# A change to a kernel

A Trainium2 kernel in raw Bass. Each change is traced through the code before it is run; then its result is given, and at the end why.

## The inputs

The reference program's inputs, by name, type and shape:

~~~text
L0_attn_x: float32 [4, 512, 256]
L0_attn_pre_norm_w: float32 [256]
L0_attn_w_a: float32 [256, 256]
L0_attn_w_i: float32 [256, 256]
L0_attn_w_v: float32 [256, 256]
L0_attn_out_proj_w: float32 [256, 256]
L0_attn_decay_bias: float32 [256]
L0_attn_ffn_norm_w: float32 [256]
L0_attn_w_gate_up: float32 [256, 2048]
L0_attn_w_down: float32 [1024, 256]
L0_ffn_w_router: float32 [256, 8]
L0_ffn_w_fc: float32 [8, 256, 256]
L0_ffn_w_proj: float32 [8, 256, 256]
~~~

## The kernel

This version passes the check below. Parts that the changes do not touch are left out, as marked.

~~~python
import concourse.bass as bass
from concourse import mybir
from contextlib import ExitStack
ALU = mybir.AluOpType
ACT = mybir.ActivationFunctionType
F32 = mybir.dt.float32
F32R = mybir.dt.float32r
F16 = mybir.dt.float16
BF16 = mybir.dt.bfloat16
I32 = mybir.dt.int32
U32 = mybir.dt.uint32
AX = mybir.AxisListType
# ... lines 13 to 19 left out
KB = 1024
class Chain:
    def __init__(self, eng, sem):
        self.eng, self.sem, self.n = eng, sem, 0
    def step(self, ins):
        ins.then_inc(self.sem, 1)
        self.n += 1
        self.eng.wait_ge(self.sem, self.n)
def recurrent_moe_block(nc, x, pre_norm_w, w_a, w_i, w_v, out_proj_w, decay_bias, ffn_norm_w,
                        w_gate_up, w_down, w_router, w_fc, w_proj, out):
    B, S, D = x.shape
# ... lines 31 to 49 left out
    with ExitStack() as ctx:
        def sem(name):
            return ctx.enter_context(nc.semaphore(name))
# ... lines 53 to 70 left out
        before, ones_bf = put("before", [P, P], BF16), put("ones_bf", [P, P], BF16)
# ... lines 72 to 90 left out
        def halves(name, shape, hi, lo):
            return put(name + "_hi", shape, F32R, hi), put(name + "_lo", shape, F32R, lo), put(name + "_raw", shape, F32, lo)
# ... lines 93 to 113 left out
        gu = [put(f"gu{u}", [P, S], F32, gu_at + 2 * KB * u) for u in range(2)]
# ... lines 115 to 156 left out
        aT = [(small(f"aT{u}_hi", [P, K, P], F32R), small(f"aT{u}_lo", [P, K, P], F32R)) for u in range(2)]
        yb = [small(f"yb{u}", [P, D]) for u in range(YB)]
        assert over[0] <= moe_at + 20 * KB - 256
        h2 = [h2_first] + [put("h2", [P, J, D], F32, cum_at)] * (B - 1)
        junk = [junk_first] + [put("junk", [P, J, D], BF16, cum_at)] * (B - 1)
        ps = ctx.enter_context(nc.psum_tensor("ps", [P, 8, 512], F32))
# ... lines 163 to 169 stand in the diff
        xh_stored = [sem(f"xh_stored{b}") for b in range(B)]
        xT_done, hT_hi, hT_split, xhT_copied = sem("xT_done"), sem("hT_hi"), sem("hT_split"), sem("xhT_copied")
        logit_done, logit_copied = sem("logit_done"), sem("logit_copied")
        q2_ready, q_ready = sem("q2_ready"), sem("q_ready")
        zero_row, zero_stored = sem("zero_row"), sem("zero_stored")
        x_copied = sem("x_copied")
        aiv_done, a_ready, ig_ready, iv_ready = sem("aiv_done"), sem("a_ready"), sem("ig_ready"), sem("iv_ready")
        square_ready, sqrt_ready, signal_ready, rec_ready = (sem("square_ready"), sem("sqrt_ready"),
                                                             sem("signal_ready"), sem("rec_ready"))
        o_done, x1_done, ssq_ready, rn2_ready = sem("o_done"), sem("x1_done"), sem("ssq_ready"), sem("rn2_ready")
        h2_ready, h2T_done, h2T_hi, h2T_split = sem("h2_ready"), sem("h2T_done"), sem("h2T_hi"), sem("h2T_split")
        gap_ready, prob_ready, w_tok_ready, w_tok_stored = (sem("gap_ready"), sem("prob_ready"), sem("w_tok_ready"),
                                                            sem("w_tok_stored"))
        both_ready, count_done, count_taken = sem("both_ready"), sem("count_done"), sem("count_taken")
        block_ready, lane_ready = sem("block_ready"), sem("lane_ready")
        slots_done, routed, experts_ready = sem("slots_done"), sem("routed"), sem("experts_ready")
        g_done, u_done, sg_ready, gu_ready = sem("g_done"), sem("u_done"), sem("sg_ready"), sem("gu_ready")
        gu_hi, gu_split, down_done, down_added = sem("gu_hi"), sem("gu_split"), sem("down_done"), sem("down_added")
        acc_added = [sem(f"acc_added{b}") for b in range(B)]
        xg_loaded = [sem(f"xg_loaded{u}") for u in range(XG)]
        t1_done, xg_hi, xg_split = sem("t1_done"), sem("xg_hi"), sem("xg_split")
        fc_done, relu_done, act_ready = sem("fc_done"), sem("relu_done"), sem("act_ready")
        t2_done, a_hi, a_split = sem("t2_done"), sem("a_hi"), sem("a_split")
        pj_done, p_ready, y_ready = sem("pj_done"), sem("p_ready"), sem("y_ready")
        y_added = [sem(f"y_added{u}") for u in range(2)]
        out_ready, out_stored = sem("out_ready"), sem("out_stored")
        def rows(w):
            return w.rearrange("(k p) n -> p k n", p=P)
        pieces = []
        for n, w in enumerate((w_a, w_i, w_v)):
            pieces.append((rows(w), [h[:, :, n * D:(n + 1) * D] for h in Waiv]))
        for side in range(2):
            for n in (0, FF):
                col = side * 512 + n
                pieces.append((rows(w_gate_up)[:, :, col:col + 512], [h[:, :, col:col + 512] for h in Wgu]))
            pieces.append((w_down[side * 4 * P:(side + 1) * 4 * P].rearrange("(m p) n -> p m n", p=P),
                           [h[:, 4 * side:4 * side + 4, :] for h in Wd]))
        FFN_FIRST, FFN_ALL = 6, len(pieces)
        for w, halved in ((w_fc, Wfc), (w_proj, Wpj)):
            for e in (0, 2, 4, 6):
                pieces.append((w[e:e + 2].rearrange("e (k p) n -> p (e k) n", p=P),
                               [h[:, e:e + 2].rearrange("p e k n -> p (e k) n") for h in halved]))
# ... lines 212 to 217 stand in the diff
        def rec_bank(b, n):
            return 2 + (6 * b + n) % 5
        def rec_taken(b, n):
            return (a_ready, ig_ready, iv_ready)[n // 2], K * b + n % 2 + 1
        FIRST = 8
        LAST = 24
# ... lines 224 to 228 left out
        def first_block(d):
            return sum((3 if e == LAST else 2) + (e in PROJECT) + (e in TURN) for e in range(FIRST, d))
# ... lines 231 to 237 left out
        def gu_bank(d):
            if d < FIRST:
                return 2 * ((d + 1) % 2)
            return 0 if d <= LAST else 2 * ((d - LAST) % 2)
        def gu_bank_before(d):
            for e in range(d - 1, -1, -1):
                if gu_bank(e) == gu_bank(d):
# ... lines 245 to 249 left out
        def _(sp):
            def load_x(b):
                sp.dma_start(X[b][:, :, :], x_t[b]).then_inc(x_loaded[b], 16)
            def load_piece(n):
                sp.dma_start(pieces[n][1][2], pieces[n][0]).then_inc(w_loaded[n], 16)
# ... lines 255 to 261 left out
            for n in range(3, FFN_FIRST):
                load_piece(n)
            sp.dma_start(Wo[:, :, :], rows(out_proj_w)).then_inc(wo_loaded, 16)
            for n in range(FFN_FIRST, UNDER_SCAN):
# ... lines 266 to 279 left out
            for n in range(UNDER_ROUTING, ALL):
# ... lines 281 to 290 left out
        def _(pe):
            def product(dst, lhs, rhs, start, stop, group=False):
                return nc.tensor.matmul(dst, lhs, rhs, start=start, stop=stop, skip_group_check=group)
            def keep_clock(n, bank):
                for _ in range(n):
                    nc.tensor.matmul(ps[:, bank, 0:P], ones_bf[:, :], before[:, :], start=True, stop=True)
            def transpose_tokens(src, bank, done):
                for k in range(K):
                    for j in range(J):
                        last = nc.tensor.transpose(ps[:, bank + k, j * P:(j + 1) * P],
# ... lines 301 to 307 left out
            def logits(c):
# ... lines 309 to 311 left out
                for j in range(J):
                    t = J * c + j
                    for k in range(K):
                        last = nc.tensor.matmul(ps[:, LOGIT, t * E:(t + 1) * E], xhT[c % 2][:, k, j * P:(j + 1) * P],
                                                Wr[:, k, :], start=k == 0, stop=k == K - 1)
                last.then_inc(logit_done, 1)
            def aiv(b, n):
                what, r = n // 2, n % 2
                if n == 0:
                    pe.wait_ge(hT_split, K * (b + 1))
                    if b == 0:
                        pe.wait_ge(w_lo, 3)
                p = 6 * b + n - 5
                if p >= 0:
                    pe.wait_ge(*rec_taken(p // 6, p % 6))
                col = what * D + r * P
                for m, (l, h) in enumerate(PRODUCTS):
                    for k in range(K):
                        last = product(ps[:, rec_bank(b, n), :], Waiv[l][:, k, col:col + P], hT[b][h][:, k, :],
                                       m + k == 0, m == 2 and k == K - 1)
                last.then_inc(aiv_done, 1)
            def output_projection(b, side):
                if side == 0:
# ... lines 335 to 338 left out
                    elif b == 1:
                        pe.wait_ge(routed, 1)
                        pe.wait_ge(count_taken, 1)
                    else:
                        pe.wait_ge(*[(gu_ready, d + 1) for d in PROJECT if PROJECT[d] == b][0])
                for j in (2 * side, 2 * side + 1):
                    for k in range(K):
                        last = nc.tensor.matmul(ps[:, aside(b) + side, (j % 2) * D:(j % 2 + 1) * D],
                                                dec[b][:, k, j * P:(j + 1) * P], Wo[:, k, :], start=k == 0, stop=k == K - 1)
                last.then_inc(o_done, 1)
            def transpose_h2(b, k):
# ... lines 350 to 355 left out
                for j in range(J):
                    last = nc.tensor.transpose(ps[:, aside(b) + k, j * P:(j + 1) * P], h2[b][:, j, k * P:(k + 1) * P], ident[:, :])
                last.then_inc(h2T_done, 1)
            def count():
                pe.wait_ge(both_ready, 1)
                bothv = both[:, :, :].rearrange("p e t -> p (e t)")
                nc.tensor.matmul(ps[:, 7, 0:E * T], before[:, :], bothv, start=True, stop=True)
                nc.tensor.matmul(ps[:, 7, E * T:2 * E * T], ones_bf[:, :], bothv, start=True, stop=True).then_inc(count_done, 1)
            def slots():
                pe.wait_ge(a_ready, K * B)
                for k in range(TOP):
                    pe.wait_ge(block_ready, k + 1)
                    pe.wait_ge(lane_ready, 2 * k + 2)
                    for n in range(k * T, (k + 1) * T):
                        last = nc.tensor.matmul(ps[:, 6, 0:NB + 1], at_lane[:, n, :], id_block[:, n, :],
                                                start=n == 0, stop=n == TOP * T - 1)
                last.then_inc(slots_done, 1)
            def gate_up(d, side, part=None):
                b, m = divmod(d, M)
                if side == 0 and part in (None, 0):
# ... lines 376 to 382 stand in the diff
                        pe.wait_ge(x1_done, J * PROJECT[d - 1] + 2)
                    if d - 1 in TURN:
                        pe.wait_ge(h2T_split, K * TURN[d - 1] + 1)
                    if d == LAST + 1:
                        pe.wait_ge(a_split, NB)
# ... lines 388 to 393 stand in the diff
                        pe.wait_ge(h2T_split, K * (TURN[d - 1] + 1))
                col = side * FF + m * P
                steps = [(l, h, k) for l, h in PRODUCTS for k in range(K)]
                lo, hi = (0, len(steps)) if part is None else (3 * part, 3 * part + 3)
                for n in range(lo, hi):
                    l, h, k = steps[n]
                    last = product(ps[:, gu_bank(d) + side, :], Wgu[l][:, k, col:col + P], h2T[b % 2][h][:, k, :],
                                   n == 0, n == len(steps) - 1, part is not None)
                if hi == len(steps):
                    last.then_inc(g_done if side == 0 else u_done, 1)
            def down(d, js=range(J)):
# ... lines 405 to 410 stand in the diff
                        pe.wait_ge(iv_ready, K * B)
                for j in js:
                    for n, (l, h) in enumerate(PRODUCTS):
                        last = product(ps[:, DOWN + j // 2, (j % 2) * D:(j % 2 + 1) * D],
                                       guT[d % 2][l][:, j * P:(j + 1) * P], Wd[h][:, m, :],
                                       m == 0 and j % 2 == 0 and n == 0, m == M - 1 and n == 2, True)
# ... lines 417 to 422 left out
            aiv(0, 0)
            aiv(0, 1)
            transpose_x(1)
            aiv(0, 2)
            aiv(0, 3)
            logits(0)
            aiv(0, 4)
            aiv(0, 5)
            transpose_x(2)
            aiv(1, 0)
            logits(1)
            aiv(1, 1)
            transpose_x(3)
            logits(2)
            aiv(1, 2)
            logits(3)
            aiv(1, 3)
            output_projection(0, 0)
            output_projection(0, 1)
            aiv(1, 4)
            aiv(1, 5)
            count()
            for n in range(6):
# ... lines 446 to 456 stand in the diff
                    down(d - 1)
                if d == PROJECT_1:
                    output_projection(1, 0)
                    output_projection(1, 1)
                if d == TURN_1:
                    transpose_h2(1, 0)
# ... lines 463 to 472 left out
            def block_transpose(bank, src, done):
                for k in range(K):
                    last = nc.tensor.transpose(ps[:, bank, k * P:(k + 1) * P], src[:, k * P:(k + 1) * P], ident[:, :])
                last.then_inc(done, 1)
            def layer(bank, lhs, w, v, done):
                for n, (l, h) in enumerate(PRODUCTS):
                    for k in range(K):
                        last = product(ps[:, bank, 0:D], lhs[l][:, k, :], w[h][:, v, k, :],
                                       n + k == 0, n == 2 and k == K - 1)
                last.then_inc(done, 1)
            def expert_in(i):
                if i < NB:
                    pe.wait_ge(xg_loaded[i % XG], 16 * (i // XG + 1))
                    if i:
                        pe.wait_ge(xg_split, i)
                    else:
                        pe.wait_ge(gu_ready, FIRST - 1)
# ... lines 490 to 496 stand in the diff
                    else:
                        pe.wait_ge(count_taken, 1)
                    layer(PJ, aT[i % 2], Wpj, expert[i - 2], pj_done)
            def expert_out(i):
                if 0 <= i - 1 < NB:
                    pe.wait_ge(act_ready, i)
                    if i - 1:
                        pe.wait_ge(a_split, i - 1)
                    block_transpose(T2, act_e[(i - 1) % 2], t2_done)
                if i < NB:
                    pe.wait_ge(xg_split, i + 1)
                    if i:
# ... lines 509 to 515 stand in the diff
                    mine = blocks_of(d)
                    for v, i in enumerate(mine):
                        if i % XG == 0:
                            load_experts(i)
                        expert_in(i)
                        if v == 0:
                            gate_up(d, 0, 0)
# ... lines 523 to 552 left out
                        transpose_h2(TURN[d], 1)
            down(B * M - 1)
        @block.scalar
        def _(act):
            A = nc.scalar
            def weights_hi(n):
                if n == UNDER_SCAN:
# ... lines 560 to 566 stand in the diff
                    t = J * c + j
                    last = A.activation(X[c][:, j, :], X[c][:, j, :], ACT.Identity, scale=rn1[:, t:t + 1],
                                        bias=nb1[:, t:t + 1])
                last.then_inc(xh_ready[c], 1)
            def store_xh(c):
                act.wait_ge(xh_ready[c], 1)
                act.dma_start(xh_t[c], X[c][:, :, :]).then_inc(xh_stored[c], 16)
            def split_h(c):
# ... lines 575 to 579 left out
                for k in range(K):
                    A.activation(hT[c][0][:, k, :], ps[:, TX + k, :], ACT.Copy,
                                 scale=pre_w[:, k:k + 1]).then_inc(hT_hi, 1)
            def copy_xh(c):
# ... lines 584 to 586 left out
                A.activation(xhT[c % 2][:, :, :], ps[:, TX:TX + 2, :], ACT.Copy).then_inc(xhT_copied, 1)
            def decay(b, r):
# ... lines 589 to 591 left out
                A.activation(dec[b][:, r, :], ps[:, rec_bank(b, r), :], ACT.Sigmoid, bias=bias[:, r:r + 1]).then_inc(a_ready, 1)
            def input_gate(b, r):
                act.wait_ge(aiv_done, 6 * b + 3 + r)
                A.activation(gi[b][:, r, :], ps[:, rec_bank(b, 2 + r), :], ACT.Sigmoid).then_inc(ig_ready, 1)
            def decay_squares(b):
                for r in range(K):
                    act.wait_ge(a_ready, K * b + r + 1)
                    if b == 1:
                        act.wait_ge(rec_ready, r + 1)
                    if b >= 2:
                        act.wait_ge(aiv_done, 6 * 3)
                    A.activation(gain[b][:, r, :], dec[b][:, r, :], ACT.Square).then_inc(square_ready, 1)
            def gains(b):
                for r in range(K):
                    act.wait_ge(square_ready, K * b + r + 1)
                    A.activation(gain[b][:, r, :], gain[b][:, r, :], ACT.Sqrt, scale=-1.0,
                                 bias=one[:, 0:1]).then_inc(sqrt_ready, 1)
            def squares(b):
                for j in range(J):
                    act.wait_ge(x1_done, J * b + j + 1)
                    last = A.activation(junk[b][:, j, :], X[b][:, j, :], ACT.Square, accum_out=ssq[:, J * b + j:J * b + j + 1])
                last.then_inc(ssq_ready, 1)
            def normalise(b):
                act.wait_ge(rn2_ready, b + 1)
                for j in range(J):
                    last = A.activation(h2[b][:, j, :], X[b][:, j, :], ACT.Copy, scale=rn2[:, J * b + j:J * b + j + 1])
                last.then_inc(h2_ready, 1)
            def split_h2(b):
                if b >= 2:
                    act.wait_ge(u_done, M * (b - 1))
                for k in range(K):
                    act.wait_ge(h2T_done, K * b + k + 1)
                    A.activation(h2T[b % 2][0][:, k, :], ps[:, aside(b) + k, :], ACT.Copy,
                                 scale=ffn_w[:, k:k + 1]).then_inc(h2T_hi, 1)
            def probabilities():
                act.wait_ge(gap_ready, 1)
                for k, sign in enumerate((1.0, -1.0)):
                    A.activation(prob[:, k, :], gap[:, :], ACT.Sigmoid, scale=sign).then_inc(prob_ready, 1)
            def gate(d):
# ... lines 631 to 637 stand in the diff
                    act.wait_ge(down_done, d - 1)
                if d < 2:
                    act.wait_ge(logit_done, B)
                A.activation(guT[d % 2][0][:, :], gu[d % 2][:, :], ACT.Copy).then_inc(gu_hi, 1)
            flat = "p k n -> p (k n)"
            def block_in(i):
                act.wait_ge(t1_done, i + 1)
                if i >= 2:
                    act.wait_ge(fc_done, i - 1)
                A.activation(xgT[i % 2][0][:, :, :].rearrange(flat), ps[:, T1, 0:D], ACT.Copy).then_inc(xg_hi, 1)
            def block_y(i):
# ... lines 649 to 652 left out
                A.activation(yb[i % YB][:, :], ps[:, PJ, 0:D], ACT.Copy,
                             scale=p_slot[:, i % 4:i % 4 + 1]).then_inc(y_ready, 1)
            def block_middle(i):
# ... lines 656 to 658 left out
                A.activation(aT[i % 2][0][:, :, :].rearrange(flat), ps[:, T2, 0:D], ACT.Copy).then_inc(a_hi, 1)
            def block_relu(i):
# ... lines 661 to 663 left out
                A.activation(act_e[i % 2][:, :], ps[:, FC, 0:D], ACT.Relu).then_inc(relu_done, 1)
# ... lines 665 to 668 left out
            for n in range(3):
                weights_hi(n)
# ... lines 671 to 683 left out
            decay_squares(0)
            split_h(2)
            gains(0)
            copy_xh(2)
            store_xh(3)
            split_h(3)
            copy_xh(3)
            decay(1, 0)
            decay(1, 1)
# ... lines 693 to 746 stand in the diff
                if d <= LAST:
                    for v, i in enumerate(blocks_of(d)):
                        block_in(i)
                        if v == 0 and d > FIRST:
                            split_gu(d - 1)
                        if i >= 2:
                            block_y(i - 2)
                        if v == 0:
                            gate(d)
# ... lines 756 to 758 left out
                        if v == 0 and d - 1 in PROJECT:
                            squares(PROJECT[d - 1])
                        if v == 1 and d in TURN:
                            normalise(TURN[d])
                else:
                    if d == LAST + 1:
                        split_gu(d - 1)
# ... lines 766 to 768 left out
                    gate(d)
                    split_gu(d)
# ... lines 771 to 779 left out
        def _(dve):
            chain = Chain(dve, dve_chain)
            V = nc.vector
            def statistics(c):
# ... lines 784 to 790 left out
                V.tensor_scalar(negm[:, J * c:J * (c + 1)], mv[:, J * c:J * (c + 1), 0], -1.0, None, ALU.mult)
                V.tensor_scalar(tv[:, J * c:J * (c + 1)], mv[:, J * c:J * (c + 1), 1], 1.0 + RMS_EPS,
                                LN_EPS * RMS_EPS, ALU.mult, ALU.add).then_inc(var_ready, 1)
            def normalise_x(c):
                dve.wait_ge(rstd_ready, c + 1)
                for j in range(J):
                    t = J * c + j
                    last = V.tensor_scalar(X[c][:, j, :], X[c][:, j, :], mv[:, t, 0:1], rn1[:, t:t + 1],
                                           ALU.subtract, ALU.mult)
                last.then_inc(xh_ready[c], 1)
            def split_h(c):
                for k in range(K):
                    dve.wait_ge(hT_hi, K * c + k + 1)
                    V.scalar_tensor_tensor(out=hT[c][1][:, k, :], in0=ps[:, TX + k, :], scalar=pre_w[:, k:k + 1],
                                           in1=hT[c][0][:, k, :].bitcast(F32), op0=ALU.mult,
                                           op1=ALU.subtract).then_inc(hT_split, 1)
            def scales():
                chain.step(V.tensor_scalar(q2[:, :], mv[:, :, 1], LN_EPS, None, ALU.add))
                chain.step(V.reciprocal(qt[:, :], q2[:, :]))
                chain.step(V.tensor_tensor(qt[:, :], qt[:, :], mv[:, :, 1], ALU.mult))
                V.tensor_scalar(q2[:, :], qt[:, :], RMS_EPS, None, ALU.add).then_inc(q2_ready, 1)
            def gated_value(b, r):
                dve.wait_ge(ig_ready, K * b + r + 1)
                dve.wait_ge(aiv_done, 6 * b + 5 + r)
                V.tensor_tensor(gi[b][:, r, :], gi[b][:, r, :], ps[:, rec_bank(b, 4 + r), :], ALU.mult).then_inc(iv_ready, 1)
            def signal(b, r):
                dve.wait_ge(sqrt_ready, K * b + r + 1)
                dve.wait_ge(iv_ready, K * b + r + 1)
                V.scalar_tensor_tensor(out=gi[b][:, r, :], in0=gain[b][:, r, :], scalar=GAIN_MIN, in1=gi[b][:, r, :],
                                       op0=ALU.max, op1=ALU.mult).then_inc(signal_ready, 1)
            def cumulate(b, r):
                dve.wait_ge(square_ready, K * b + r + 1)
                dve.wait_ge(signal_ready, K * b + r + 1)
                if b >= 2:
                    dve.wait_ge(h2T_done, K * b)
                chain.step(V.tensor_scalar(dec[b][:, r, :], dec[b][:, r, :], DECAY_MIN, None, ALU.max))
                chain.step(V.tensor_tensor_scan(cum[:, r, :], restart[:, :], dec[b][:, r, :], 0.0, ALU.max, ALU.mult))
            def recur(b, r):
                chain.step(V.scalar_tensor_tensor(out=gi[b][:, r, :], in0=cum[:, r, :], scalar=1.0, in1=gi[b][:, r, :],
                                                  op0=ALU.min, op1=ALU.mult))
                V.tensor_tensor_scan(dec[b][:, r, :], dec[b][:, r, :], gi[b][:, r, :], 0.0,
                                     ALU.mult, ALU.add).then_inc(rec_ready, 1)
            def add_residual(b, side):
# ... lines 834 to 836 left out
                for j in (2 * side, 2 * side + 1):
                    V.scalar_tensor_tensor(out=X[b][:, j, :], in0=X[b][:, j, :], scalar=q[:, J * b + j:J * b + j + 1],
                                           in1=ps[:, aside(b) + side, (j % 2) * D:(j % 2 + 1) * D],
                                           op0=ALU.mult, op1=ALU.add).then_inc(x1_done, 1)
            def split_h2(b):
                for k in range(K):
                    dve.wait_ge(h2T_hi, K * b + k + 1)
                    V.scalar_tensor_tensor(out=h2T[b % 2][1][:, k, :], in0=ps[:, aside(b) + k, :], scalar=ffn_w[:, k:k + 1],
                                           in1=h2T[b % 2][0][:, k, :].bitcast(F32), op0=ALU.mult,
                                           op1=ALU.subtract).then_inc(h2T_split, 1)
            def take_logits():
                dve.wait_ge(logit_done, B)
                ins = V.tensor_copy(logit[:, :, :], ps[:, LOGIT, 0:T * E].rearrange("p (t e) -> p t e", e=E))
                ins.then_inc(logit_copied, 1)
            def top_two():
# ... lines 852 to 855 left out
                for k in range(TOP):
# ... lines 857 to 859 left out
                    chain.step(V.tensor_tensor(tmp[:, :, :], tmp[:, :, :], rank_te, ALU.mult))
# ... lines 861 to 863 left out
                    if k == 0:
                        chain.step(V.scalar_tensor_tensor(out=lg2[:, :, :], in0=mask[:, 0, :, :], scalar=LOW,
                                                          in1=logit[:, :, :], op0=ALU.mult, op1=ALU.add))
                        work = lg2
                V.tensor_tensor(both[:, :, :].rearrange("p e t -> p t e"), mask[:, 0, :, :], mask[:, 1, :, :],
                                ALU.add).then_inc(both_ready, 1)
                dve.wait_ge(q_ready, 1)
                chain.step(V.tensor_tensor(gap[:, :], best[:, 0, :], best[:, 1, :], ALU.subtract))
                V.tensor_tensor(gap[:, :], gap[:, :], q[:, :], ALU.mult).then_inc(gap_ready, 1)
            def take_counts():
                dve.wait_ge(count_done, 1)
                flat = "p e t -> p (e t)"
                before_ps, count_ps = ps[:, 7, 0:E * T], ps[:, 7, E * T:2 * E * T]
                chain.step(V.tensor_tensor_scan(upto[:, :, :].rearrange(flat), ones[:, :], count_ps, 0.0,
                                                ALU.mult, ALU.add))
                chain.step(V.tensor_tensor(upto[:, :, :].rearrange(flat), upto[:, :, :].rearrange(flat), count_ps,
                                           ALU.subtract))
                V.tensor_tensor(slot[:, :, :].rearrange(flat), upto[:, :, :].rearrange(flat), before_ps, ALU.add)
                ins = V.tensor_reduce(cnt_e[:, :], count_ps.rearrange("p (e t) -> p e t", t=T), AX.X, ALU.add)
                ins.then_inc(count_taken, 1)
            def place_tokens():
                dve.wait_ge(count_taken, 1)
                chain.step(V.tensor_scalar(cnt_i[:, :], cnt_e[:, :], float(P - 1), None, ALU.add))
                chain.step(V.tensor_scalar(nblk_i[:, :], cnt_i[:, :], 7, None, ALU.logical_shift_right))
                chain.step(V.tensor_copy(nblk[:, :], nblk_i[:, :]))
                chain.step(V.tensor_tensor_scan(blk_end[:, :], ones[:, 0:E], nblk[:, :], 0.0, ALU.mult, ALU.add))
                chain.step(V.tensor_tensor(shift[:, :], blk_end[:, :], nblk[:, :], ALU.subtract))
                chain.step(V.scalar_tensor_tensor(out=shift[:, :], in0=shift[:, :], scalar=float(P),
                                                  in1=upto[:, :, 0], op0=ALU.mult, op1=ALU.subtract))
                chain.step(V.tensor_tensor(slot[:, :, :], slot[:, :, :], shift[:, :, None].to_broadcast([P, E, T]),
                                           ALU.add))
                for k in range(TOP):
                    last = V.tensor_tensor(picked[:, k, :, :], mask[:, k, :, :],
                                           slot[:, :, :].rearrange("p e t -> p t e"), ALU.mult)
                chain.step(last)
                chain.step(V.tensor_reduce(slot_f[:, :], picked[:, :, :, :].rearrange("p k t e -> p (k t) e"),
                                           AX.X, ALU.add))
# ... lines 901 to 905 left out
            def blocks(k):
# ... lines 907 to 910 left out
                V.tensor_tensor(id_block[:, mine, :], at_block[:, mine, :],
                                token[:, :, None].to_broadcast(tb), ALU.mult).then_inc(block_ready, 1)
            def lanes(part):
                if part == 0:
                    dve.wait_ge(zero_stored, 48)
                n = TOP * T // 4
                mine = slice(part * n, (part + 1) * n)
                V.tensor_tensor(at_lane[:, mine, :], lane16[:, None, :].to_broadcast([P, n, P]),
                                lo_f[:, mine, None].to_broadcast([P, n, P]), ALU.is_equal).then_inc(lane_ready, 1)
            def experts():
# ... lines 921 to 923 left out
                chain.step(V.tensor_reduce(expert_f[:, :], past[:, :, :], AX.X, ALU.add))
                V.tensor_scalar(expert_u[:, :], expert_f[:, :], float(E - 1), None, ALU.min)
                V.tensor_scalar(one_of[:, :, 0], past[:, :, 0], -1.0, 1.0, ALU.mult, ALU.add)
                V.tensor_tensor(one_of[:, :, 1:E], past[:, :, 0:E - 1], past[:, :, 1:E],
                                ALU.subtract).then_inc(experts_ready, 1)
            def token_weights():
                dve.wait_ge(prob_ready, TOP)
                for k in range(TOP):
                    last = V.tensor_tensor(prob[:, k, :], prob[:, k, :], q2[:, :], ALU.mult)
                chain.step(last)
                te = [P, T, E]
                V.tensor_tensor(tmp[:, :, :], mask[:, 0, :, :], prob[:, 0, :, None].to_broadcast(te), ALU.mult)
                chain.step(V.tensor_tensor(lg2[:, :, :], mask[:, 1, :, :], prob[:, 1, :, None].to_broadcast(te),
                                           ALU.mult))
                V.tensor_tensor(w_tok[:, :, :], tmp[:, :, :], lg2[:, :, :], ALU.add).then_inc(w_tok_ready, 1)
            def block_list():
                dve.wait_ge(slots_done, 1)
                chain.step(V.tensor_scalar(row_of[:, :], ps[:, 6, 0:NB + 1], 0.0, lane_p[:, 0:1], ALU.is_equal,
# ... lines 942 to 957 stand in the diff
            def split_gu(d):
                dve.wait_ge(gu_hi, d + 1)
                V.tensor_tensor(guT[d % 2][1][:, :], gu[d % 2][:, :], guT[d % 2][0][:, :].bitcast(F32),
                                ALU.subtract).then_inc(gu_split, 1)
            def take_down(b):
                dve.wait_ge(h2_ready, b + 1)
                dve.wait_ge(down_done, M * (b + 1))
                for side in range(2):
                    two = X[b][:, 2 * side:2 * side + 2, :].rearrange("p j d -> p (j d)")
                    last = V.tensor_tensor(two, two, ps[:, DOWN + side, :], ALU.add)
                last.then_inc(down_added, 1)
            def add_down(b):
                dve.wait_ge(acc_added[b], 32)
                dve.wait_ge(down_done, M * (b + 1))
                for side in range(2):
                    two = X[b][:, 2 * side:2 * side + 2, :].rearrange("p j d -> p (j d)")
                    V.tensor_tensor(two, two, ps[:, DOWN + side, :], ALU.add).then_inc(out_ready, 1)
            def block_weight(i):
# ... lines 976 to 980 left out
                V.scalar_tensor_tensor(out=picks[:, i % 2, :], in0=xg[i % XG][:, D:ROW], scalar=1.0,
                                       in1=one_of[:, i, :], op0=ALU.mult, op1=ALU.mult,
                                       accum_out=p_slot[:, i % 4:i % 4 + 1]).then_inc(p_ready, 1)
            flat = "p k n -> p (k n)"
            def block_in(i):
                dve.wait_ge(xg_hi, i + 1)
                V.tensor_tensor(xgT[i % 2][1][:, :, :].rearrange(flat), ps[:, T1, 0:D],
                                xgT[i % 2][0][:, :, :].rearrange(flat).bitcast(F32), ALU.subtract).then_inc(xg_split, 1)
            def block_square(i):
                dve.wait_ge(relu_done, i + 1)
                V.tensor_tensor(act_e[i % 2][:, :], ps[:, FC, 0:D], act_e[i % 2][:, :], ALU.mult).then_inc(act_ready, 1)
            def block_middle(i):
                dve.wait_ge(a_hi, i + 1)
                V.tensor_tensor(aT[i % 2][1][:, :, :].rearrange(flat), ps[:, T2, 0:D],
                                aT[i % 2][0][:, :, :].rearrange(flat).bitcast(F32), ALU.subtract).then_inc(a_split, 1)
# ... lines 996 to 1003 left out
            V.tensor_scalar(lane_p[:, :], token[:, 0:1], float(N), None, ALU.add)
            chain.step(V.tensor_scalar(rank8[:, :], lane[:, 0:E], -1.0, float(E), ALU.mult, ALU.add))
# ... lines 1006 to 1010 left out
            gated_value(0, 0)
            gated_value(0, 1)
            split_h(2)
            signal(0, 0)
            signal(0, 1)
            cumulate(0, 0)
            recur(0, 0)
            split_h(3)
            cumulate(0, 1)
            recur(0, 1)
            take_logits()
            top_two()
            gated_value(1, 0)
            gated_value(1, 1)
            take_counts()
# ... lines 1026 to 1081 stand in the diff
                        block_in(i)
                        if v == 0 and d - 1 in PROJECT:
                            add_residual(PROJECT[d - 1], 1)
                        if v == 0:
                            split_gu(d - 1)
                        if v == 1:
                            up(d)
                        if i >= 1:
# ... lines 1090 to 1098 stand in the diff
                            recur(2, d - 9)
                        if d in (15, 16) and v == 0:
                            cumulate(3, d - 15)
                        if d in (15, 16) and v == 1:
                            recur(3, d - 15)
                else:
                    if d == LAST + 1:
                        split_gu(d - 1)
                        block_middle(NB - 1)
                    up(d)
                    split_gu(d)
# ... lines 1110 to 1124 left out
        def _(pool):
# ... lines 1126 to 1144 left out
            def root_x(c):
# ... lines 1146 to 1148 left out
                G.tensor_tensor(nb1[:, mine], rn1[:, mine], negm[:, mine], ALU.mult).then_inc(rstd_ready, 1)
            def root_q():
                pool.wait_ge(q2_ready, 1)
                G.tensor_tensor(q[:, :], q2[:, :], half[:, :], ALU.pow).then_inc(q_ready, 1)
            def root_h2(b):
                pool.wait_ge(ssq_ready, b + 1)
                mine = slice(J * b, J * (b + 1))
                chain.step(G.tensor_scalar(sn[:, mine], ssq[:, mine], 1.0 / D, RMS_EPS, ALU.mult, ALU.add))
                G.tensor_tensor(rn2[:, mine], sn[:, mine], minus_half[:, mine], ALU.pow).then_inc(rn2_ready, 1)
            def weights_lo(n):
# ... lines 1159 to 1164 stand in the diff
                    pool.wait_ge(p_ready, i - XG + 1)
                pool.indirect_dma_start(out=xg[i % XG][:, :], out_offset=None, in_=xh_dram,
                                        in_offset=bass.IndirectOffsetOnAxis(ap=gather_u[:, i:i + 1], axis=0)
                                        ).then_inc(xg_loaded[i % XG], 16)
            def scatter(i):
                pool.wait_ge(y_ready, i + 1)
                if i >= 2:
                    pool.wait_ge(*added(i - 2))
                pool.indirect_dma_start(out=acc_dram[i % 2], in_=yb[i % YB][:, :], in_offset=None, compute_op=ALU.add,
                                        out_offset=bass.IndirectOffsetOnAxis(ap=gather_u[:, i:i + 1], axis=0)
                                        ).then_inc(y_added[i % 2], 16)
            def add_sum(u, b):
                pool.dma_start(X[b][:, :, :], acc_t[u][b], accum_op=ALU.add).then_inc(acc_added[b], 16)
            root_x(0)
            for n in range(3):
                weights_lo(n)
# ... lines 1181 to 1194 stand in the diff
                pool.wait_ge(xh_stored[c], 16)
            pool.wait_ge(w_tok_stored, 16)
# ... lines 1197 to 1202 stand in the diff
                    if i + XG < NB:
                        gather(i + XG)
                    if i >= 3:
                        scatter(i - 3)
                    if v == 0 and d - 1 in PROJECT:
                        root_h2(PROJECT[d - 1])
# ... lines 1209 to 1248 left out
~~~

## The check

Each version is built for the chip and then run in the instruction-level simulator with its race detector on. The run must end, and the outputs must be finite and agree with the reference within bounds. A version can fail by a data race, a semaphore race, a deadlock, NaN or inf, wrong values, a read of memory that it has not written, or a refusal by the build. The simulator fills memory that was never written with NaN and refuses most reads of bytes that still belong to an earlier tile.

## Change 1, to the kernel above

~~~diff
--- before.py
+++ after.py
@@ -163,7 +163,7 @@
         x_loaded = [sem(f"x_loaded{b}") for b in range(B)]
         small_loaded, router_loaded, wo_loaded = sem("small_loaded"), sem("router_loaded"), sem("wo_loaded")
         consts_ready = sem("consts_ready")
-        w_hi, w_lo, we_lo = sem("w_hi"), sem("w_lo"), sem("we_lo")
+        w_hi, w_lo, w_minus = sem("w_hi"), sem("w_lo"), sem("w_minus")
         dve_chain, pool_chain = sem("dve_chain"), sem("pool_chain")
         var_ready, rstd_ready = sem("var_ready"), sem("rstd_ready")
         xh_ready = [sem(f"xh_ready{b}") for b in range(B)]
@@ -212,6 +212,7 @@
         ALL = len(pieces)
         UNDER_SCAN, UNDER_ROUTING = ALL - 4, ALL - 1
         w_loaded = [sem(f"w_loaded{n}") for n in range(ALL)]
+        w_whole = {n: sem(f"w_whole{n}") for n in range(3, ALL)}
         TX, LOGIT = 0, 7
         T1, T2, FC, PJ = 2, 3, 6, 7
         DOWN = 4
@@ -376,7 +377,7 @@
                     if m == 0:
                         pe.wait_ge(h2T_split, K * (b + 1))
                     if b == 0 and m in (0, 4):
-                        pe.wait_ge(w_lo, FFN_FIRST if m == 0 else FFN_ALL)
+                        pe.wait_ge(w_whole[3 if m == 0 else 6], 16)
                     if d == 0:
                         pe.wait_ge(ig_ready, K * B)
                     if d - 1 in PROJECT:
@@ -388,6 +389,8 @@
                     if gu_bank_before(d) is not None:
                         pe.wait_ge(gu_ready, gu_bank_before(d) + 1)
                 if side == 1 and part in (None, 0):
+                    if b == 0 and m in (0, 4):
+                        pe.wait_ge(w_whole[4 if m == 0 else 7], 16)
                     if d - 1 in PROJECT:
                         pe.wait_ge(x1_done, J * (PROJECT[d - 1] + 1))
                     if d - 1 in TURN:
@@ -405,6 +408,8 @@
                 b, m = divmod(d, M)
                 if js[0] == 0:
                     pe.wait_ge(gu_split, d + 1)
+                    if b == 0 and m in (0, 4):
+                        pe.wait_ge(w_whole[5 if m == 0 else 8], 16)
                     if m == 0 and b:
                         pe.wait_ge(down_added, b)
                     if m == 0 and b == 0:
@@ -446,11 +451,13 @@
                 aiv(2, n)
             transpose_h2(0, 0)
             transpose_h2(0, 1)
-            for n in range(6):
+            for n in range(5):
                 aiv(3, n)
             for d in range(FIRST):
                 gate_up(d, 0)
                 gate_up(d, 1)
+                if d == 1:
+                    aiv(3, 5)
                 if d == SLOTS:
                     slots()
                 if d:
@@ -490,7 +497,8 @@
                     block_transpose(T1, xg[i % XG], t1_done)
                 if 0 <= i - 2 < NB:
                     if i == 2:
-                        pe.wait_ge(we_lo, ALL - FFN_ALL)
+                        for n in range(FFN_ALL + 4, ALL):
+                            pe.wait_ge(w_whole[n], 16)
                     pe.wait_ge(a_split, i - 1)
                     if i - 2:
                         pe.wait_ge(y_ready, i - 2)
@@ -509,7 +517,8 @@
                         pe.wait_ge(act_ready, i)
                     else:
                         pe.wait_ge(routed, 1)
-                        pe.wait_ge(we_lo, 4)
+                        for n in range(FFN_ALL, FFN_ALL + 4):
+                            pe.wait_ge(w_whole[n], 16)
                     layer(FC, xgT[i % 2], Wfc, expert[i], fc_done)
             for d in range(FIRST, B * M):
                 if d <= LAST:
@@ -560,7 +569,10 @@
                     act.wait_ge(aiv_done, 6 * B)
                     act.wait_ge(signal_ready, K * B)
                 act.wait_ge(w_loaded[n], 16)
-                A.activation(pieces[n][1][0], pieces[n][1][2], ACT.Copy).then_inc(w_hi, 1)
+                hi, lo, raw = pieces[n][1]
+                A.activation(hi, raw, ACT.Copy).then_inc(w_hi, 1)
+                if n >= 3:
+                    A.activation(lo, raw, ACT.Copy, scale=-1.0).then_inc(w_minus, 1)
             def normalise_x(c):
                 act.wait_ge(rstd_ready, c + 1)
                 for j in range(J):
@@ -631,7 +643,7 @@
                 act.wait_ge(g_done, d + 1)
                 if d >= 2:
                     act.wait_ge(gu_split, d - 1)
-                A.activation(gu[d % 2][:, :], ps[:, gu_bank(d), :], ACT.Sigmoid if d < 2 else ACT.Silu).then_inc(sg_ready, 1)
+                A.activation(gu[d % 2][:, :], ps[:, gu_bank(d), :], ACT.Silu).then_inc(sg_ready, 1)
             def split_gu(d):
                 act.wait_ge(gu_ready, d + 1)
                 if d >= 2:
@@ -693,54 +705,54 @@
             weights_hi(3)
             input_gate(1, 0)
             input_gate(1, 1)
+            decay_squares(1)
+            gains(1)
+            squares(0)
             weights_hi(4)
-            weights_hi(5)
-            squares(0)
             decay(2, 0)
             decay(2, 1)
             normalise(0)
             input_gate(2, 0)
             input_gate(2, 1)
             split_h2(0)
-            decay_squares(1)
+            weights_hi(5)
             decay_squares(2)
             decay(3, 0)
             decay(3, 1)
             probabilities()
-            weights_hi(6)
+            decay_squares(3)
             input_gate(3, 0)
             input_gate(3, 1)
-            weights_hi(7)
+            gains(2)
+            gains(3)
             gate(0)
-            decay_squares(3)
-            weights_hi(8)
+            weights_hi(6)
             split_gu(0)
             gate(1)
-            gains(1)
-            gains(2)
-            gains(3)
+            weights_hi(7)
             split_gu(1)
             gate(2)
-            weights_hi(9)
+            weights_hi(8)
             split_gu(2)
             gate(3)
-            weights_hi(10)
+            weights_hi(9)
             split_gu(3)
             gate(4)
-            weights_hi(11)
+            weights_hi(10)
             split_gu(4)
             squares(1)
             gate(5)
-            weights_hi(12)
+            weights_hi(11)
             split_gu(5)
             normalise(1)
             gate(6)
-            weights_hi(13)
+            weights_hi(12)
             split_gu(6)
             split_h2(1)
             gate(7)
+            weights_hi(13)
+            split_gu(7)
             weights_hi(14)
-            split_gu(7)
             weights_hi(15)
             weights_hi(ALL - 1)
             for d in range(FIRST, B * M):
@@ -942,16 +954,8 @@
                                            ALU.mult))
                 V.scalar_tensor_tensor(out=gather_u[:, :], in0=ps[:, 6, 0:NB + 1], scalar=float(N), in1=row_of[:, :],
                                        op0=ALU.add, op1=ALU.add).then_inc(routed, 1)
-            def weights_lo(n):
-                dve.wait_ge(w_hi, n + 1)
-                hi, lo, raw = pieces[n][1]
-                V.tensor_tensor(lo, raw, hi.bitcast(F32), ALU.subtract).then_inc(we_lo, 1)
-            def gate(d):
+            def up(d):
                 dve.wait_ge(sg_ready, d + 1)
-                chain.step(V.tensor_tensor(gu[d % 2][:, :], gu[d % 2][:, :], ps[:, gu_bank(d), :], ALU.mult))
-            def up(d):
-                if d >= 2:
-                    dve.wait_ge(sg_ready, d + 1)
                 dve.wait_ge(u_done, d + 1)
                 V.tensor_tensor(gu[d % 2][:, :], gu[d % 2][:, :], ps[:, gu_bank(d) + 1, :],
                                 ALU.mult).then_inc(gu_ready, 1)
@@ -1026,56 +1030,48 @@
             add_residual(0, 0)
             add_residual(0, 1)
             place_tokens()
+            signal(1, 0)
+            signal(1, 1)
             split_h2(0)
             gated_value(2, 0)
             gated_value(2, 1)
             blocks(0)
             blocks(1)
             gated_value(3, 0)
-            gated_value(3, 1)
             lanes(0)
             token_weights()
-            gate(0)
+            lanes(1)
+            lanes(2)
+            lanes(3)
             up(0)
-            lanes(1)
+            gated_value(3, 1)
             split_gu(0)
-            lanes(2)
-            gate(1)
             up(1)
-            lanes(3)
+            cumulate(1, 0)
             split_gu(1)
-            signal(1, 0)
-            signal(1, 1)
+            recur(1, 0)
             up(2)
             experts()
             split_gu(2)
-            cumulate(1, 0)
-            recur(1, 0)
+            cumulate(1, 1)
             up(3)
             block_list()
+            recur(1, 1)
             split_gu(3)
-            cumulate(1, 1)
-            recur(1, 1)
             up(4)
             signal(2, 0)
             split_gu(4)
             add_residual(1, 0)
             add_residual(1, 1)
             signal(2, 1)
+            up(5)
             signal(3, 0)
-            up(5)
+            split_gu(5)
             signal(3, 1)
-            weights_lo(9)
-            split_gu(5)
-            weights_lo(10)
             up(6)
-            weights_lo(11)
             split_gu(6)
-            weights_lo(12)
             split_h2(1)
             up(7)
-            weights_lo(13)
-            weights_lo(14)
             for d in range(FIRST, B * M):
                 if d <= LAST:
                     for v, i in enumerate(blocks_of(d)):
@@ -1090,9 +1086,6 @@
                             block_middle(i - 1)
                         block_square(i)
                         block_weight(i)
-                        if d == FIRST and v == 0:
-                            weights_lo(15)
-                            weights_lo(16)
                         if d in (9, 10) and v == 0:
                             cumulate(2, d - 9)
                         if d in (9, 10) and v == 1:
@@ -1159,6 +1152,9 @@
                 pool.wait_ge(w_hi, n + 1)
                 hi, lo, raw = pieces[n][1]
                 G.tensor_tensor(lo, raw, hi.bitcast(F32), ALU.subtract).then_inc(w_lo, 1)
+            def weights_whole(n):
+                pool.wait_ge(w_minus, n - 2)
+                pool.dma_start(pieces[n][1][1], pieces[n][0].bitcast(F32R), accum_op=ALU.add).then_inc(w_whole[n], 16)
             def gather(i):
                 if i >= XG:
                     pool.wait_ge(t1_done, i - XG + 1)
@@ -1181,14 +1177,11 @@
             for c in range(1, B):
                 root_x(c)
             root_q()
-            weights_lo(3)
+            weights_whole(3)
+            weights_whole(4)
             root_h2(0)
-            pool.wait_ge(count_taken, 1)
-            for n in range(4, 6):
-                weights_lo(n)
-            pool.wait_ge(lane_ready, 4)
-            for n in range(6, 9):
-                weights_lo(n)
+            for n in range(5, 13):
+                weights_whole(n)
             root_h2(1)
             pool.wait_ge(routed, 1)
             for c in range(B):
@@ -1197,6 +1190,8 @@
             pool.wait_ge(zero_stored, 48)
             for i in range(XG):
                 gather(i)
+            for n in range(13, ALL):
+                weights_whole(n)
             pool.wait_ge(x_copied, 16)
             for d in range(FIRST, LAST + 1):
                 for v, i in enumerate(blocks_of(d)):
~~~

### Trace

Step 1. The hunks, in order.
- Semaphores: `we_lo` becomes `w_minus`, and `w_whole` is a dict for n = 3 to ALL-1.
- PE `gate_up` and `down`: waits on `w_lo` become waits on `w_whole[3..8]`.
- PE main order: `aiv(3, 5)` moves behind `gate_up(1, 1)`, and the expert waits use `w_whole[9..16]`.
- ACT `weights_hi`: a second activation writes `lo` with scale -1.0 and increments `w_minus`.
- ACT `gate`: always `Silu`.
- ACT order: squares, gains and `weights_hi` are reshuffled.
- DVE: `weights_lo` and `gate` go, `up` waits for `sg_ready` at every d, and the scans and lanes are reordered.
- Pool: `weights_whole` is an accumulating DMA into `lo`. Its calls are 3, 4, `root_h2(0)`, 5 to 12, `root_h2(1)`, the gathers, then 13 to ALL-1.

Step 2. Piece numbers. Three pieces come from w_a, w_i and w_v. Each side of the loop adds two gate_up pieces and one down piece, so side 0 holds 3, 4, 5 and side 1 holds 6, 7, 8. That makes FFN_ALL = 9. Eight expert pieces follow, 9 to 16, so ALL = 17. The waits in `gate_up` (3/6 for side 0, 4/7 for side 1) and in `down` (5/8) name the right pieces. The fc pieces are 9 to 12 and the proj pieces 13 to 16, matching `range(FFN_ALL, FFN_ALL + 4)` and `range(FFN_ALL + 4, ALL)`.

Step 3. Does `lo` get the right value? `halves` places `_raw` at the address of `_lo`. ACT first writes `hi` from `raw`, then `A.activation(lo, raw, ACT.Copy, scale=-1.0)` works in place and leaves minus the rounded weight. The Pool DMA adds the original weight from DRAM, which gives raw - hi, the same quantity the removed subtraction made. Is the operand legal? The Trainium skill, on DMA, ties accumulate and cast to the GpSimd queue, and this DMA is issued there. It does not say whether a float32r accumulate has any further condition. The same page warns that an accumulate must not overlap another access to its bytes: `w_minus` is waited on before the DMA, and PE waits for 16 on a separate semaphore per piece.

Step 4. `aiv(3, 5)` moved. Its bank is 2 + 23 % 5 = 5, and DOWN + 1 is also 5. Could `down(0)` overwrite it unread? PE issues `aiv(3, 5)` after `gate_up(1, 1)` and before `down(0)`, and `down(0)` waits `iv_ready` at K * B = 8, which includes `gated_value(3, 1)`. The previous user of bank 5 is aiv(3, 0), and `rec_taken(3, 0)` is `a_ready` 7. `gate_up(0)` uses banks 2 and 3, freed by `ig_ready` 8; `gate_up(1)` uses 0 and 1. DVE runs `gated_value(3, 1)` after `up(0)`, and `up(0)` does not need `aiv(3, 5)`. This closes.

Step 5. `up` without the DVE `gate`. With Silu, `gu` already holds the gated value, and `up` multiplies it by bank + 1. `sg_ready` d + 1 orders the read. The value is unchanged.

Step 6. Scans of b = 1. ACT `decay_squares(1)` waits `rec_ready` 1 and 2, given by `recur(0, 0)` and `recur(0, 1)` early on DVE. `gains(1)` then raises `sqrt_ready` to 4, so `signal(1, 0)` and `signal(1, 1)` can run. `square_ready` and `sqrt_ready` keep the batch order 0, 1, 2, 3. `recur(1, 1)` precedes `add_residual(1, 0)`, so `squares(1)`, whose junk shares `cum_at` with the h2 buffer, follows the last reader of `cum`. The full placement of `gain` is in left-out lines.

Step 7. Pool's first new calls against ACT. `weights_whole(n)` waits `w_minus` at n - 2. Piece 3 needs 1, raised by `weights_hi(3)`. Piece 4 needs 2. ACT runs `squares(0)`, `weights_hi(4)`, then `normalise(0)`. `normalise(0)` waits `rn2_ready` 1 from `root_h2(0)`, which Pool runs after `weights_whole(4)`. Since `weights_hi(4)` stands before `normalise(0)`, this pair makes progress. Piece 5 needs 3, and `weights_hi(5)` stands after `normalise(0)` on ACT, but by then Pool has done `root_h2(0)`. Good.

Step 8. The same question for batch 1. Pool runs `for n in range(5, 13): weights_whole(n)`, then `root_h2(1)`. The last trip, n = 12, waits `w_minus` >= 10. ACT's new order, from the hunk, is:
- `gate(4)`, `weights_hi(10)`, `split_gu(4)`, `squares(1)`
- `gate(5)`, `weights_hi(11)`, `split_gu(5)`, `normalise(1)`
- `gate(6)`, `weights_hi(12)`, `split_gu(6)`.

Before `normalise(1)`, ACT has run `weights_hi` for 3 to 11, which is nine increments of `w_minus`. The tenth belongs to `weights_hi(12)`, after `normalise(1)`.

`normalise(1)` begins with `act.wait_ge(rn2_ready, b + 1)`, that is 2. Only `root_h2` increments `rn2_ready`, once per batch: `root_h2(0)` gives 1 and `root_h2(1)` gives 2. `root_h2(1)` stands on Pool behind `weights_whole(12)`.

Step 9. Is the cycle real? Pool waits for `w_minus` 10, which ACT gives only past `normalise(1)`. ACT waits there for `rn2_ready` 2, which Pool gives only past `weights_whole(12)`. Each engine's stream goes on only in program order past a wait, so neither can be stepped over. Could another increment help? `w_minus` is raised only in `weights_hi` for n >= 3, and each of 3 to 16 has its printed call, so the left-out ACT lines between `range(3)` and `weights_hi(3)` offer no natural source. The other `root_h2` call is `root_h2(PROJECT[d - 1])` in the later block loop, also behind the wait. In the old order Pool ran only up to `weights_lo(8)` before `root_h2(1)`, with `w_hi` 9 given by ACT before `gate(1)`, so there was no cycle.

Step 10. Does anything fail before that point? PE, DVE and ACT reach d = 5 by the waits above: `squares(1)` gets `x1_done` 8 from `add_residual(1, *)`, which follows `split_gu(4)` on DVE. On ACT and Pool, expert pieces 13 to 16 come after the stall. No earlier race or unwritten read shows in the printed lines. A build objection to the float32r accumulate is possible but nothing printed supports it.

Step 11. Weighing. The stall between `weights_whole(12)` on Pool and `normalise(1)` on ACT holds on every schedule, since it rests on counts 9 and 10 and on program order alone. The other changes close, apart from the float32r accumulate, which remains a small uncertainty. The forecast is a deadlock.

Verdict before the run: it deadlocks (chance of passing: 3 in 100).

### Result

The version deadlocked.

~~~text
DeadlockException: Deadlock detected!
simulate(): machine quiescent with 9 timeline(s) still parked — deadlock:
  Core 0: PL waits for ACT, ACT waits for PL.
  Core 0: PL is stuck at I-5438 (DMACopy, kernel.py:1157): w_minus (Sem110) is 9 and must be >= 10. ACT I-3735 (Activation, kernel.py:575) would add 1, but comes 7 instructions after I-3726, where ACT is stuck; 4 more instructions would add to it.
  Core 0: ACT is stuck at I-3726 (Activation, kernel.py:629): rn2_ready (Sem145) is 1 and must be >= 2. PL I-5442 (TensorTensor, kernel.py:1150) would add 1, but comes 2 instructions after I-5438, where PL is stuck; 2 more instructions would add to it.
  Core 0: SP is stuck at I-229 (DMACopy, kernel.py:285): acc_added0 (Sem170) is 0 and must be >= 32. PL I-5852 (DMACopy, kernel.py:1173) would add 16, but comes 244 instructions after I-5438, where PL is stuck; 1 more instruction would add to it.
  Core 0: DVE is stuck at I-4769 (EventSemaphore, just before kernel.py:960): sg_ready (Sem164) is 6 and must be >= 7. ACT I-3732 (Activation, kernel.py:646) would add 1, but comes 5 instructions after I-3726, where ACT is stuck; 25 more instructions would add to it.
  Core 0: PE is stuck at I-815 (EventSemaphore, just before kernel.py:358): h2_ready (Sem146) is 1 and must be >= 2. ACT I-3729 (Activation, kernel.py:629) would add 
~~~

## Why change 1 failed

Another version passed the same check. Against the failing version:

~~~diff
--- before.py
+++ after.py
@@ -1180,9 +1180,11 @@
             weights_whole(3)
             weights_whole(4)
             root_h2(0)
-            for n in range(5, 13):
+            for n in range(5, 11):
                 weights_whole(n)
             root_h2(1)
+            for n in range(11, 13):
+                weights_whole(n)
             pool.wait_ge(routed, 1)
             for c in range(B):
                 pool.wait_ge(xh_stored[c], 16)
~~~

Pool and ACT wait on each other. On Pool, `for n in range(5, 13): weights_whole(n)` stands before `root_h2(1)`. The last trip, n = 12, runs `pool.wait_ge(w_minus, n - 2)`, so it needs 10. ACT adds one to `w_minus` for each `weights_hi(n)` with n >= 3. Its order puts `weights_hi(3)` to `weights_hi(11)`, nine increments, before `normalise(1)`, and `weights_hi(12)` after it. `normalise(1)` waits for `rn2_ready` at 2, whose second increment comes from `root_h2(1)`, behind the stuck DMA.

The message shows both ends: `w_minus` is 9 at PL I-5438, and `rn2_ready` is 1 at ACT I-3726. The SP, DVE and PE stalls it shows lead back to these two.

The repair cuts the first loop to `range(5, 11)`, whose last wait is for 8, runs `root_h2(1)`, and then takes pieces 11 and 12. `rn2_ready` therefore reaches 2 before Pool asks for `w_minus` 10. That cures the cycle; it removes no check.

The code's counts and each engine's program order decide the case. A chip would hang too (not run): the skill page on hangs names an unsatisfiable set of semaphore waits as a cause.

The trace in hindsight. The forecast was right. Steps 8 and 9 decided it: nine increments of `w_minus` before `normalise(1)`, ten needed by `weights_whole(12)`, and `root_h2(1)` behind that. The message prints the same 9 and 10, and `rn2_ready` at 1 against 2.

Step 6's "whose junk shares `cum_at` with the h2 buffer" holds for batch 1: the printed lists put `junk[1]` and `h2[1]` at that address, and only batch 0 uses `h2_first` and `junk_first`.

Step 6 left the placement of `gain` to unprinted lines, and step 9 leaned on left-out ACT lines holding no further call; the message's count of 9 bears that out. The float32r accumulate doubt is settled for the build and simulator only: the repaired version keeps it and passes.

To carry over. When work moves to another engine's queue with a counted wait, count the increments the producer issues before each point where it waits for that queue, and check that no item of the queue ahead of the one it waits for needs more.
